# A change to a kernel

A Trainium2 kernel in Tile for eight cores. Each change is traced through the code before it is run; then its result is given, and at the end why.

## The reference

~~~python
import numpy as np
import jax
import jax.numpy as jnp
def _softmax(x, axis=-1):
    return jax.nn.softmax(x, axis=axis)
def _gelu(x):
    return jax.nn.gelu(x, approximate=True)
def _silu(x):
    return jax.nn.silu(x)
def _sigmoid(x):
    return jax.nn.sigmoid(x)
def _layernorm(x, axis=-1, eps=1e-05):
    m = jnp.mean(x, axis=axis, keepdims=True)
    v = jnp.var(x, axis=axis, keepdims=True)
    return (x - m) / jnp.sqrt(v + eps)
def _scatter_add(tgt, idx, src, axis=0):
    return tgt.at[idx].add(src)
def _segment_sum(src, seg, n):
    return jax.ops.segment_sum(src, seg, n)
kernel_name = 'mk_cond_resid_d1_seqx_r2_324d77'
def setup_float32(seed: int=0):
    np.random.seed(seed)
    _w = jnp.asarray
    def _rec_inputs():
        import jax
        import jax.numpy as jnp
        _rk = jax.random.key(0)
        x = 7.22e-05 + 1 * jax.random.normal(jax.random.fold_in(_rk, 1), (16, 512, 1024), jnp.float32)
        _lenS = 512 - jax.random.randint(jax.random.fold_in(_rk, 7), (16,), 0, max(1, 512 // 4) + 1, jnp.int32)
        _lenS2 = 512 - jax.random.randint(jax.random.fold_in(_rk, 8), (16,), 0, max(1, 512 // 4) + 1, jnp.int32)
        cond_2048 = jax.random.bernoulli(jax.random.fold_in(_rk, 11), 0.5063, (16, 1024)).astype(jnp.float32)
        return (x, cond_2048)
    x, cond_2048 = _rec_inputs()
    def _L0_cond_setup():
        import jax, jax.numpy as jnp
        import numpy as np
        NH = 8
        NEG = -1e+30
        key = jax.random.key(0)
        k1, k2, k3, k4 = jax.random.split(key, 4)
        B, D, T = (4, 512, 1024)
        x = jax.random.normal(k1, (B, D, T), dtype=jnp.float32)
        mask = jax.random.randint(k2, (B, T), 0, 2).astype(jnp.float32)
        lim = float(np.sqrt(6.0 / (D + D)))
        Wq = jax.random.uniform(k3, (D, D), dtype=jnp.float32, minval=-lim, maxval=lim)
        Wo = jax.random.uniform(k4, (D, D), dtype=jnp.float32, minval=-lim, maxval=lim)
        return {'x': x, 'mask': mask, 'Wq': Wq, 'Wo': Wo}
    _L0_cond_all = _L0_cond_setup()
    _L0_cond_in = {k: v for k, v in _L0_cond_all.items() if k in ('Wq', 'Wo')}
    del _L0_cond_all
    return {'x': x, 'cond_2048': cond_2048, 'L0_cond_Wq': _L0_cond_in['Wq'], 'L0_cond_Wo': _L0_cond_in['Wo']}
def reference_float32(x, cond_2048, L0_cond_Wq, L0_cond_Wo):
    import jax
    import jax.numpy as jnp
    def _L0_cond_ref(x, mask, Wq, Wo):
        import jax, jax.numpy as jnp
        import numpy as np
        NH = 8
        NEG = -1e+30
        B, D, T = x.shape
        dk = D // NH
        scale = 1.0 / jnp.sqrt(jnp.asarray(dk, x.dtype))
        xt = jnp.transpose(x, (0, 2, 1))
        q = xt @ Wq.T
        qh = q.reshape(B, T, NH, dk).transpose(0, 2, 1, 3)
        scores = scale * jnp.einsum('bhqd,bhkd->bhqk', qh, qh)
        cmask = mask[:, None, None, :]
        rmask = mask[:, None, :, None]
        logits = (scores * cmask + (1.0 - cmask) * NEG) * rmask
        attn = jax.nn.softmax(logits, axis=-1)
        ctx = jnp.einsum('bhqk,bhkd->bhqd', attn, qh)
        ctx = ctx.transpose(0, 2, 1, 3).reshape(B, T, D)
        out = ctx @ Wo.T
        return jnp.transpose(out, (0, 2, 1))
    x = x + _L0_cond_ref(x, cond_2048, L0_cond_Wq, L0_cond_Wo)
    return x
_drawn_inputs = setup_float32
def setup_float32(seed=0):
    import zlib
    import numpy as np
    out = dict(_drawn_inputs(seed))
    spreads = {}
    factors = {}
    for name, (base, spread) in spreads.items():
        noise = np.random.default_rng([zlib.crc32(name.encode()), seed]).standard_normal(out[name].shape)
        drawn = base * np.exp(spread * noise) if base else spread * noise
        out[name] = jnp.asarray(drawn.astype(out[name].dtype))
    for name, factor in factors.items():
        out[name] = (out[name] * factor).astype(out[name].dtype)
    return out
def setup_inputs():
    return {k: jnp.asarray(v).astype(jnp.bfloat16) for k, v in setup_float32(0).items()}
def reference(**inputs):
    out = reference_float32(**{k: v.astype(jnp.float32) for k, v in inputs.items()})
    return jax.tree.map(lambda v: v.astype(jnp.bfloat16), out)
~~~

## The kernel

This version passes the check below.

~~~python
import numpy as np
from concourse import mybir
from concourse.libnrt import get_dma_mask_from_physical, logical_to_physical_core_id
BF = mybir.dt.bfloat16
F16 = mybir.dt.float16
F32 = mybir.dt.float32
I32 = mybir.dt.int32
U16 = mybir.dt.uint16
U32 = mybir.dt.uint32
AF = mybir.ActivationFunctionType
ALU = mybir.AluOpType
AX = mybir.AxisListType
ET = mybir.EngineType
NB = 2
H = 8
DK = 64
D = 512
T = 1024
NS = 576
NSG = 641
MCOL = NSG
UCOL = 0
SCALE = 0.125
NEG = -1e30
NRC = NB * 3 * 4
TINY = 1e-30
QC = [[(0, 192), (192, 256), (448, 128)], [(0, 192), (192, 192), (384, 192)]]
TC = [[(0, 304), (304, 464), (768, 256)], [(0, 304), (304, 352), (656, 368)]]
TG = [[306, 468, 258], [306, 354, 372]]
NSW = 128
def input_shard_spec():
    return {
        "x": (("core_a", "core_b", "hbm"), None, None),
        "cond_2048": (("core_a", "core_b", "hbm"), None),
    }
def _consts():
    p = np.arange(128)
    cols = {}
    parts = []
    at = 0
    def put(name, a):
        nonlocal at
        a = np.asarray(a, dtype=np.float32)
        cols[name] = (at, at + a.shape[1])
        parts.append(a)
        at += a.shape[1]
    put("ident", np.eye(128))
    put("upper", (p[:, None] < p[None, :]))
    put("half", np.stack([np.broadcast_to(((p % 16) // 8 == h)[None, :], (128, 128)) for h in range(2)], 1).reshape(128, 256))
    put("sel", np.stack([(p[:, None] == 2 * np.arange(64)[None, :] + h) for h in range(2)], 1).reshape(128, 128))
    put("iota16", np.broadcast_to(np.arange(16)[None], (128, 16)))
    ic = np.concatenate([np.arange(36), np.arange(32, 36), [0]])
    put("iotac", np.broadcast_to(ic[None], (128, 41)))
    put("tval", p[:, None] * 8 + np.arange(8)[None])
    lim = np.zeros((128, NB, 8))
    for b in range(NB):
        for c, (t0, tw) in enumerate(TC[b]):
            t = p[:, None] * 8 + np.arange(8)[None]
            lim[:, b][(t >= t0) & (t < t0 + tw)] = QC[b][c][0] + QC[b][c][1]
    put("limit", lim.reshape(128, NB * 8))
    put("slot", np.stack([p, 128 + p, 256 + p, 384 + p, 512 + p % 64], 1))
    return np.concatenate(parts, 1).astype(np.float16), cols
def dense(tc, nc, m_in, xs, wqT, woT, ident, early, slots, open_link, link, links, out):
    HT = T // 2
    land = [slots(early[pr], 0, 2 * HT) for pr in range(2)]
    def view(core, b, half, pr):
        return out[core * NB + b].rearrange("(a p) t -> p a t", p=128)[:, 2 * pr:2 * pr + 2, half * HT:(half + 1) * HT]
    def send(b, half, y):
        open_link(f"d{b}{half}", (0, 1), land)
        cc = link[0]
        for pr in range(2):
            sems = cc.sems[7 * pr:7 * pr + 7]
            for arm in tc.SwitchCoreId([ET.Pool, ET.SP], n=NSW):
                me = arm.logical % 8
                root = logical_to_physical_core_id(arm.logical - me, arm.node_id_4)
                if me == 0:
                    cc.wait_entry_barrier(synchronizes=[])
                    nc.sync.dma_start(out=view(0, b, half, pr), in_=y[pr][:])
                    for r in range(1, 8):
                        ph = logical_to_physical_core_id(arm.logical + r, arm.node_id_4)
                        cc.wait_inc(sems[r - 1], bin(get_dma_mask_from_physical(ph, root)).count("1"), acquire=[land[pr][:, r - 1]])
                        nc.sync.dma_start(out=view(r, b, half, pr), in_=land[pr][:, r - 1].rearrange("p (a t) -> p a t", a=2))
                else:
                    mask = get_dma_mask_from_physical(int(arm) % 128, root)
                    cc.remote_dma(land[pr][:, me - 1], y[pr][:].rearrange("p a t -> p (a t)"), remote_sem=sems[me - 1], pid=root % 8, routing_id=arm.pa.rid, dma_engine_mask=mask)
    with tc.sbuf_pool(name="dense", bufs=1) as dp, tc.sbuf_pool(name="dense2", bufs=2) as d2, tc.psum_pool(name="dps", bufs=2) as ps:
        ones = dp.tile([1, 128], BF, name="d_ones")
        nc.vector.memset(ones[:], 1.0)
        for b in range(NB):
            mrow = dp.tile([1, T], BF, name="d_mrow")
            mcol = dp.tile([128, 8], BF, name="d_mcol")
            nc.sync.dma_start(out=mrow[:], in_=m_in[b:b + 1, :])
            nc.sync.dma_start(out=mcol[:], in_=m_in[b].rearrange("(a p) -> p a", p=128))
            rmask = dp.tile([128, 8], F32, name="d_rmask")
            nc.vector.tensor_copy(out=rmask[:], in_=mcol[:])
            cm = dp.tile([128, T], F32, name="d_cm")
            for i in range(2):
                mp = ps.tile([128, 512], F32, name="d_mp", tag="a")
                nc.tensor.matmul(mp[:], lhsT=ones[:], rhs=mrow[:, 512 * i:512 * i + 512], start=True, stop=True)
                nc.vector.tensor_copy(out=cm[:, 512 * i:512 * i + 512], in_=mp[:])
            bias = dp.tile([128, T], F32, name="d_bias")
            nc.vector.tensor_scalar(out=bias[:], in0=cm[:], scalar1=1.0, scalar2=-NEG, op0=ALU.subtract, op1=ALU.mult)
            qd = dp.tile([128, 4, T], BF, name="d_q")
            vd = dp.tile([128, 8, D], BF, name="d_v")
            for hp in range(4):
                for i in range(2):
                    qp = ps.tile([128, 512], F32, name="d_qp", tag="a")
                    for dt in range(4):
                        nc.tensor.matmul(qp[:], lhsT=wqT[:, dt, 128 * hp:128 * hp + 128], rhs=xs[b][:, dt, 512 * i:512 * i + 512], start=dt == 0, stop=dt == 3)
                    nc.vector.tensor_copy(out=qd[:, hp, 512 * i:512 * i + 512], in_=qp[:])
            for tt in range(8):
                vp = ps.tile([128, 512], F32, name="d_vp", tag="a")
                for dt in range(4):
                    nc.tensor.matmul(vp[:], lhsT=xs[b][:, dt, 128 * tt:128 * tt + 128], rhs=wqT[:, dt], start=dt == 0, stop=dt == 3)
                nc.vector.tensor_copy(out=vd[:, tt], in_=vp[:])
            for qt in range(8):
                if qt % 4 == 0:
                    y = [d2.tile([128, 2, HT], BF, name=f"d_y{pr}") for pr in range(2)]
                ctx = d2.tile([128, D], BF, name="d_ctx")
                for h in range(H):
                    r = slice(64 * (h % 2), 64 * (h % 2) + 64)
                    sp = ps.tile([128, 2, 512], F32, name="d_s", tag="s")
                    for i in range(2):
                        nc.tensor.matmul(sp[:, i], lhsT=qd[r, h // 2, 128 * qt:128 * qt + 128], rhs=qd[r, h // 2, 512 * i:512 * i + 512], start=True, stop=True)
                    L = d2.tile([128, T], F32, name="d_L")
                    nc.vector.scalar_tensor_tensor(out=L[:], in0=sp[:].rearrange("p a k -> p (a k)"), scalar=0.125, in1=cm[:], op0=ALU.mult, op1=ALU.mult)
                    nc.vector.tensor_tensor(out=L[:], in0=L[:], in1=bias[:], op=ALU.add)
                    nc.vector.tensor_scalar(out=L[:], in0=L[:], scalar1=rmask[:, qt:qt + 1], scalar2=None, op0=ALU.mult)
                    mx = d2.tile([128, 3], F32, name="d_mx")
                    nc.vector.reduce_max(out=mx[:, 0:1], in_=L[:], axis=AX.X)
                    nc.vector.tensor_scalar_mul(out=mx[:, 1:2], in0=mx[:, 0:1], scalar1=-1.0)
                    P = d2.tile([128, T], BF, name="d_P")
                    nc.scalar.activation(out=P[:], in_=L[:], func=AF.Exp, bias=mx[:, 1:2], accum_out=mx[:, 2:3])
                    tp = ps.tile([128, 8, 128], BF, name="d_tp", tag="t")
                    for kt in range(8):
                        nc.tensor.transpose(tp[:, kt], P[:, 128 * kt:128 * kt + 128], ident[:])
                    PT = d2.tile([128, 8, 128], BF, name="d_PT")
                    nc.scalar.copy(out=PT[:], in_=tp[:])
                    cx = ps.tile([128, 512], F32, name="d_cx", tag="a")
                    for kt in range(8):
                        nc.tensor.matmul(cx[:, 0:64], lhsT=PT[:, kt], rhs=vd[:, kt, 64 * h:64 * h + 64], start=kt == 0, stop=kt == 7)
                    rs = d2.tile([128, 1], F32, name="d_rs")
                    nc.vector.reciprocal(rs[:], mx[:, 2:3])
                    nc.vector.tensor_scalar(out=ctx[:, 64 * h:64 * h + 64], in0=cx[:, 0:64], scalar1=rs[:], scalar2=None, op0=ALU.mult)
                tp = ps.tile([128, 8, 128], BF, name="d_tp", tag="t")
                for hp in range(4):
                    nc.tensor.transpose(tp[:, hp], ctx[:, 128 * hp:128 * hp + 128], ident[:])
                cT = d2.tile([128, 4, 128], BF, name="d_cT")
                nc.scalar.copy(out=cT[:], in_=tp[:, 0:4])
                for mt in range(4):
                    op = ps.tile([128, 512], F32, name="d_op", tag="a")
                    for hp in range(4):
                        nc.tensor.matmul(op[:, 0:128], lhsT=woT[:, hp, 128 * mt:128 * mt + 128], rhs=cT[:, hp], start=hp == 0, stop=hp == 3)
                    nc.vector.tensor_tensor(out=y[mt // 2][:, mt % 2, 128 * (qt % 4):128 * (qt % 4) + 128], in0=op[:, 0:128], in1=xs[b][:, mt, 128 * qt:128 * qt + 128], op=ALU.add)
                if qt % 4 == 3:
                    send(b, qt // 4, y)
        links.close()
def kernel(tc, ins, outs):
    nc = tc.nc
    out = outs[0]
    x_in, m_in, wq_in, wo_in = ins["x"], ins["cond_2048"], ins["L0_cond_Wq"], ins["L0_cond_Wo"]
    carr, cc_cols = _consts()
    ctab = nc.inline_tensor(carr)
    from contextlib import ExitStack
    es = ExitStack()
    with es:
        recvp = es.enter_context(tc.sbuf_pool(name="recv", bufs=1))
        cp = es.enter_context(tc.sbuf_pool(name="const", bufs=1))
        fast = es.enter_context(ExitStack())
        wp = fast.enter_context(tc.sbuf_pool(name="work", bufs=1))
        xp = fast.enter_context(tc.sbuf_pool(name="xi", bufs=5))
        bp = fast.enter_context(tc.sbuf_pool(name="batch", bufs=2))
        pp = fast.enter_context(tc.sbuf_pool(name="probs", bufs=4))
        ps_s = fast.enter_context(tc.psum_pool(name="ps_s", bufs=2))
        ps_v = fast.enter_context(tc.psum_pool(name="ps_v", bufs=2))
        ps_m = fast.enter_context(tc.psum_pool(name="ps_m", bufs=2))
        NCH = NB * 6
        w0, w1, w2 = (2 * t for _, t in TC[0])
        early = [recvp.tile([128, 7 * (w0 + w1)], BF, name=f"early{pr}") for pr in range(2)]
        late = [recvp.tile([128, 7 * w2], BF, name=f"late{pr}") for pr in range(2)]
        next0 = [recvp.tile([128, 7 * 2 * TC[1][0][1]], BF, name=f"next{pr}") for pr in range(2)]
        def slots(tile, at, w):
            return tile[:, 7 * at:7 * (at + w)].rearrange("p (r w) -> p r w", r=7)
        recv = [slots(early[pr], 0, w0) for pr in range(2)] + [slots(early[pr], w0, w1) for pr in range(2)] + [slots(late[pr], 0, w2) for pr in range(2)]
        recv += [slots(next0[pr], 0, 2 * TC[1][0][1]) for pr in range(2)]
        n1, n2 = (2 * TC[1][c][1] for c in (1, 2))
        recv += [slots(early[pr], 0, n1) for pr in range(2)] + [slots(early[pr], n1, n2) for pr in range(2)]
        mk = cp.tile([128, NB, 8], BF, name="mk")
        ct = cp.tile([128, carr.shape[1]], F16, name="ct")
        xs = [cp.tile([128, 4, T], BF, name=f"x{b}") for b in range(NB)]
        wq = xp.tile([128, 4, D], BF, name="wq", tag="xi")
        wo = xp.tile([128, 4, D], BF, name="wo", tag="xi")
        with tc.manual_schedule(engines={ET.SP}):
            nc.sync.dma_start(out=mk[:], in_=m_in.rearrange("b (p j) -> p b j", j=8))
            nc.sync.dma_start(out=ct[:], in_=ctab[:, :])
            for pr in range(2):
                nc.sync.dma_start(out=xs[0][:, 2 * pr:2 * pr + 2], in_=x_in[0, 256 * pr:256 * (pr + 1), :].rearrange("(a p) t -> p a t", p=128))
                nc.sync.dma_start(out=wq[:, :, 256 * pr:256 * pr + 256], in_=wq_in.rearrange("(a p) i -> p a i", p=128)[:, :, 256 * pr:256 * pr + 256])
            for pr in range(2):
                nc.sync.dma_start(out=xs[1][:, 2 * pr:2 * pr + 2], in_=x_in[1, 256 * pr:256 * (pr + 1), :].rearrange("(a p) t -> p a t", p=128))
            nc.sync.dma_start(out=wo[:], in_=wo_in.rearrange("(a p) i -> p a i", p=128))
        def cst(name, lo=0, hi=None):
            a, b = cc_cols[name]
            return ct[:, a + lo:(b if hi is None else a + hi)]
        junk = cp.tile([128, 128], BF, name="junk")
        nc.vector.memset(junk[:].bitcast(U32), 0)
        one8 = cp.tile([128, 8], F32, name="one8")
        nc.vector.memset(one8[:], 1.0)
        onem = cp.tile([128, 128], F16, name="onem")
        nc.vector.memset(onem[:], 1.0)
        ident = cp.tile([128, 128], BF, name="ident")
        wqT = cp.tile([128, 4, D], BF, name="wqT")
        woT = cp.tile([128, 4, D], BF, name="woT")
        V = [wp.tile([128, 5, 4, 130], BF, name=f"V{b}") for b in range(NB)]
        qT = [wp.tile([128, 4, NS], BF, name=f"qT{b}") for b in range(NB)]
        oc = [wp.tile([128, 2, NS + 1, 2], BF, name=f"oc{b}") for b in range(NB)]
        def clear_pads(b):
            nc.gpsimd.memset(V[b][:, 4].rearrange("p a b -> p (a b)").bitcast(U32), 0)
        def warm(n):
            for _ in range(n):
                wt = ps_v.tile([128, 512], F32, name="wt", tag="pv")
                nc.tensor.matmul(wt[:], lhsT=junk[:, 0:128], rhs=junk[:].unsqueeze(1).to_broadcast([128, 4, 128]), start=True, stop=True)
        rcs = cp.tile([128, NRC, 2, 2], F32, name="rcs")
        nc.gpsimd.memset(rcs[:], 1.0)
        goods = cp.tile([128, NRC * 4 + 2 * NB * 8], F16, name="goods")
        cs = cp.tile([128, NB, 8], F16, name="cs")
        rowtot = cp.tile([128, NB], F16, name="rowtot")
        offs = cp.tile([128, 2, NB], F32, name="offs")
        vi = cp.tile([128, NB, 8], I32, name="vi")
        ab = cp.tile([128, 2, NB, 8], I32, name="ab")
        abf = cp.tile([128, 2, NB, 8], F16, name="abf")
        tm = cp.tile([128, NB, 8], F16, name="tm")
        gidx = [cp.tile([128, 41], U16, name=f"gidx{b}") for b in range(NB)]
        uidx = [[cp.tile([128, -(-TG[b][c] // 16)], U16, name=f"uidx{b}_{c}") for c in range(3)] for b in range(NB)]
        valid = cp.tile([128, NB, 5], F32, name="valid")
        vm = cp.tile([128, NB, 8], F16, name="vm")
        def number_slots():
            for b in range(NB):
                nc.vector.tensor_tensor_scan(out=cs[:, b], data0=one8[:], data1=mk[:, b], initial=0.0, op0=ALU.mult, op1=ALU.add)
            nc.vector.tensor_copy(out=rowtot[:], in_=cs[:, :, 7])
            off = ps_m.tile([128, 2, NB], F32, name="off", tag="m")
            nc.tensor.matmul(off[:, 0], lhsT=cst("upper"), rhs=rowtot[:], start=True, stop=True)
            nc.tensor.matmul(off[:, 1], lhsT=onem[:], rhs=rowtot[:], start=True, stop=True)
            nc.vector.tensor_tensor(out=tm[:], in0=mk[:], in1=cst("tval").unsqueeze(1).to_broadcast([128, NB, 8]), op=ALU.mult)
            nc.vector.tensor_copy(out=ident[:], in_=cst("ident"))
            nc.vector.tensor_copy(out=offs[:], in_=off[:])
            nc.vector.scalar_tensor_tensor(out=vi[:], in0=cs[:], scalar=-1.0, in1=offs[:, 0].unsqueeze(2).to_broadcast([128, NB, 8]), op0=ALU.add, op1=ALU.add)
            nc.vector.tensor_scalar(out=ab[:, 0], in0=vi[:], scalar1=4, scalar2=None, op0=ALU.arith_shift_right)
            nc.vector.tensor_scalar(out=ab[:, 1], in0=vi[:], scalar1=15, scalar2=None, op0=ALU.bitwise_and)
            nc.vector.tensor_copy(out=abf[:], in_=ab[:])
        bmr = [cp.tile([128, 8, 8, 16], F16, name=f"bmr{b}") for b in range(NB)]
        am = [cp.tile([128, 8, 41], F16, name=f"am{b}") for b in range(NB)]
        um = [cp.tile([128, 2, 128], F16, name=f"um{b}") for b in range(NB)]
        def gather_digits(b):
            bm = cp.tile([128, 8, 16], F16, name=f"bm{b}")
            nc.vector.tensor_tensor(out=bm[:], in0=cst("iota16").unsqueeze(1).to_broadcast([128, 8, 16]), in1=abf[:, 1, b].unsqueeze(2).to_broadcast([128, 8, 16]), op=ALU.is_equal)
            nc.vector.tensor_tensor(out=am[b][:], in0=cst("iotac").unsqueeze(1).to_broadcast([128, 8, 41]), in1=abf[:, 0, b].unsqueeze(2).to_broadcast([128, 8, 41]), op=ALU.is_equal)
            nc.vector.tensor_tensor(out=bm[:], in0=bm[:], in1=tm[:, b].unsqueeze(2).to_broadcast([128, 8, 16]), op=ALU.mult)
            nc.vector.tensor_copy(out=bmr[b][:], in_=bm[:].unsqueeze(2).to_broadcast([128, 8, 8, 16]))
        def gather_index_sum(b, gp):
            for j in range(8):
                nc.tensor.matmul(gp, lhsT=bmr[b][:, j].rearrange("p a c -> p (a c)"), rhs=am[b][:, j], start=j == 0, stop=j == 7)
        def output_digits(b):
            nc.vector.scalar_tensor_tensor(out=vm[:, b], in0=vi[:, b], scalar=1.0, in1=mk[:, b], op0=ALU.add, op1=ALU.mult)
            for h in range(2):
                nc.vector.tensor_tensor(out=um[b][:, h].rearrange("p (a j) -> p a j", j=8), in0=vm[:, b].unsqueeze(1).to_broadcast([128, 16, 8]), in1=cst("half", 128 * h, 128 * h + 128).rearrange("p (a j) -> p a j", j=8), op=ALU.mult)
        def gather_index_store(b, gp):
            nc.vector.tensor_copy(out=gidx[b][:], in_=gp)
        def output_index_sum(b, up):
            for h in range(2):
                nc.tensor.matmul(up, lhsT=um[b][:, h], rhs=cst("sel", 64 * h, 64 * h + 64), start=h == 0, stop=h == 1)
        def output_index_store(b, up):
            for c in range(3):
                w = uidx[b][c].shape[1]
                lo = TC[b][c][0] // 16
                top = float(QC[b][c][0] + QC[b][c][1])
                m = min(w, 64 - lo)
                if m < w:
                    nc.vector.memset(uidx[b][c][:], 0)
                nc.vector.tensor_scalar_min(out=uidx[b][c][:, 0:m], in0=up[:, lo:lo + m], scalar1=top)
        def transpose_weight(src, dst, its, acts):
            for it in its:
                tp = ps_m.tile([128, D], BF, name="tp", tag="m")
                for ot in range(4):
                    nc.tensor.transpose(tp[:, 128 * ot:128 * (ot + 1)], src[:, ot, 128 * it:128 * (it + 1)], ident[:])
                if it in acts:
                    nc.scalar.copy(out=dst[:, it], in_=tp[:])
                else:
                    nc.vector.tensor_copy(out=dst[:, it], in_=tp[:])
        xc = [None] * NB
        xsum = [cp.tile([128, 4], F32, name=f"xsum{b}") for b in range(NB)]
        xi = {}
        def interleave(b, dt, act):
            pr, e = dt // 2, dt % 2
            if e == 0:
                xi[b, pr] = xp.tile([128, T, 2], BF, name="xi", tag="xi")
            if act:
                nc.scalar.activation(out=xi[b, pr][:, :, e], in_=xs[b][:, dt], func=AF.Copy, accum_out=xsum[b][:, dt:dt + 1])
            else:
                nc.vector.tensor_scalar(out=xi[b, pr][:, :, e], in0=xs[b][:, dt], scalar1=1.0, scalar2=None, op0=ALU.mult, op1=ALU.add, accum_out=xsum[b][:, dt:dt + 1])
        def gather_x_slot(b):
            xc[b] = bp.tile([128, 2, NSG + 1, 2], BF, name="xc")
        def gather_x(b, pr):
            nc.gpsimd.indirect_copy(
                out=xc[b][:, pr, 0:NSG, :].bitcast(U32).rearrange("p a b -> p (a b)"),
                data=xi[b, pr][:].bitcast(U32).rearrange("p a b -> p (a b)"),
                idxs=gidx[b][:, 0:41], i_know_this_is_slow=True)
        def mark_valid(b):
            nc.vector.tensor_scalar(out=valid[:, b], in0=cst("slot"), scalar1=offs[:, 1, b:b + 1], scalar2=None, op0=ALU.is_lt)
        def valid_columns(b):
            nc.gpsimd.tensor_copy(out=V[b][:, 0:4, :, 0:130:129], in_=valid[:, b, 0:4].unsqueeze(2).unsqueeze(3).to_broadcast([128, 4, 4, 2]))
            for e in range(2):
                r = slice(64 * e, 64 * e + 64)
                nc.gpsimd.tensor_copy(out=V[b][r, 4, :, 129 * e:129 * e + 1], in_=valid[r, b, 4:5].unsqueeze(1).to_broadcast([64, 4, 1]))
        def vproj(b, vp, st, dts):
            for dt in dts:
                nc.tensor.matmul(vp, lhsT=xc[b][:, dt // 2, 128 * st:128 * (st + 1), dt % 2], rhs=wqT[:, dt], start=dt == 0, stop=dt == 3)
        def vstore(b, vp, st, act):
            v3 = vp.rearrange("p (h d) -> p h d", h=4)
            vld = valid[:, b, st:st + 1]
            if st < 4:
                if act:
                    nc.scalar.activation(out=V[b][:, st, :, 1:129], in_=v3, func=AF.Copy, scale=vld)
                else:
                    nc.vector.tensor_scalar(out=V[b][:, st, :, 1:129], in0=v3, scalar1=vld, scalar2=None, op0=ALU.mult)
            else:
                for e in range(2):
                    r = slice(64 * e, 64 * e + 64)
                    nc.vector.tensor_scalar(out=V[b][r, st, :, 1 + 64 * e:65 + 64 * e], in0=v3[r, :, 64 * e:64 * e + 64], scalar1=vld[r], scalar2=None, op0=ALU.mult)
        def transpose_q(b, hp, act):
            tp = ps_m.tile([128, 640], BF, name="tq", tag="m")
            for st in range(5):
                nc.tensor.transpose(tp[:, 128 * st:128 * (st + 1)], V[b][:, st, hp, 1:129], ident[:])
            if act and hp % 2 == 0:
                nc.scalar.copy(out=qT[b][:, hp, 0:512], in_=tp[:, 0:512])
            else:
                nc.vector.tensor_copy(out=qT[b][:, hp, 0:512], in_=tp[:, 0:512])
            nc.vector.tensor_copy(out=qT[b][0:64, hp, 512:576], in_=tp[0:64, 512:576])
            nc.vector.tensor_copy(out=qT[b][64:128, hp, 512:576], in_=tp[64:128, 576:640])
        def mean_column(b):
            for pr in range(2):
                nc.vector.tensor_scalar_mul(out=xc[b][:, pr, MCOL, :], in0=xsum[b][:, 2 * pr:2 * pr + 2], scalar1=1.0 / T)
        def uniform_sum(b, qm):
            for mt in range(4):
                for dt in range(4):
                    nc.tensor.matmul(qm[:, mt:mt + 1], lhsT=wqT[:, dt, 128 * mt:128 * (mt + 1)], rhs=xc[b][:, dt // 2, MCOL, dt % 2:dt % 2 + 1], start=dt == 0, stop=dt == 3)
        def uniform_rows(s, qm):
            s.ctxT = bp.tile([128, 4, s.qn + 1], BF, name="ctxTu", tag="ctxT")
            nc.vector.tensor_copy(out=s.ctxT[:, :, UCOL], in_=qm)
        class Chunk:
            def __init__(s, b, c):
                s.b, s.c = b, c
                s.q0, s.qn = QC[b][c]
                s.nt = -(-s.qn // 128)
                s.at = [ti * (s.qn - 128) for ti in range(s.nt)]
                s.kpt = min(4, 512 // s.qn)
                s.u = 1 if c == 0 else 0
                s.P = {}
                s.g = {}
                s.y = {}
                s.ctxT = None
            def units(s):
                u = [(s, hp, k0) for hp in range(4) for k0 in range(0, 4, s.kpt)]
                u.insert(2 if s.c == 0 else 0, (s, -1, 0))
                return u
        def fill(u):
            s, hp, k0 = u
            b, q0, qn = s.b, s.q0, s.qn
            sp = ps_s.tile([128, 2, 512], F32, name="s", tag="s")
            if hp < 0:
                for h, e in ((0, 0), (2, 1), (1, 0), (3, 1), (2, 0), (0, 1), (3, 0), (1, 1)):
                    r = slice(64 * e, 64 * e + 64)
                    nc.tensor.matmul(sp[r, h // 2, (h % 2) * qn:(h % 2 + 1) * qn], lhsT=qT[b][r, h, 512:576], rhs=qT[b][r, h, q0:q0 + qn], start=True, stop=True)
                P = pp.tile([128, 4, qn], BF, name="P4", bufs=2)
                nc.scalar.activation(out=P[:].rearrange("p (a b) q -> p a (b q)", a=2), in_=sp[:, :, 0:2 * qn], func=AF.Exp, scale=SCALE)
                s.P4 = P
            else:
                for kt in range(s.kpt):
                    for e in range(2):
                        r = slice(64 * e, 64 * e + 64)
                        nc.tensor.matmul(sp[:, e, kt * qn:(kt + 1) * qn], lhsT=qT[b][r, hp, 128 * (k0 + kt):128 * (k0 + kt + 1)], rhs=qT[b][r, hp, q0:q0 + qn], start=True, stop=True)
                P = pp.tile([128, 2, s.kpt, qn], BF, name="P", tag="P")
                nc.scalar.activation(out=P[:].rearrange("p e k q -> p e (k q)"), in_=sp[:, :, 0:s.kpt * qn], func=AF.Exp, scale=SCALE)
                s.P[hp, k0] = P
        def pv(s, hp):
            b = s.b
            o2 = ps_v.tile([128, 2, 130], F32, name="pv", tag="pv")
            s.cn = getattr(s, "cn", {})
            cn = s.cn[hp] = bp.tile([128, 2, 2, DK], BF, name="cn")
            rc = rcs[:, (b * 3 + s.c) * 4 + hp]
            nt, w = s.nt, 128
            for ti in range(nt):
                o = s.at[ti]
                for e in range(2):
                    for kt in range(5):
                        src = s.P[hp, kt // s.kpt * s.kpt][:, e, kt % s.kpt, o:o + w] if kt < 4 else s.P4[:, hp, o:o + w]
                        nc.tensor.matmul(o2[0:w, ti, 65 * e:65 * e + 65], lhsT=src, rhs=V[b][:, kt, hp, 65 * e:65 * e + 65], start=kt == 0, stop=kt == 4)
            nc.vector.reciprocal(rc[:, 0:nt], o2[0:w, 0:nt, 0:130:129])
            nc.vector.tensor_tensor(out=cn[0:w, 0:nt], in0=o2[0:w, 0:nt, 1:129].rearrange("p t (e d) -> p t e d", e=2), in1=rc[:, 0:nt].unsqueeze(3).to_broadcast([w, nt, 2, DK]), op=ALU.mult)
        def tail(s, hp):
            if s.ctxT is None:
                s.ctxT = bp.tile([128, 4, s.qn], BF, name="ctxT", tag=f"ctxT")
            tp = ps_m.tile([128, s.qn], BF, name="tc", tag="m")
            for ti in range(s.nt):
                nc.tensor.transpose(tp[:, s.at[ti]:s.at[ti] + 128], s.cn[hp][:, ti].rearrange("p e d -> p (e d)"), ident[:])
            nc.vector.tensor_copy(out=s.ctxT[:, hp, s.u:], in_=tp[:])
        def wo_proj(s, pr):
            b, c, q0, qn = s.b, s.c, s.q0, s.qn
            t0, tw = TC[b][c]
            op = ps_m.tile([128, 2, qn + s.u], F32, name="op", tag="m")
            for e in range(2):
                for hp in range(4):
                    nc.tensor.matmul(op[:, e], lhsT=woT[:, hp, 256 * pr + 128 * e:256 * pr + 128 * e + 128], rhs=s.ctxT[:, hp], start=hp == 0, stop=hp == 3)
            nc.vector.tensor_copy(out=oc[b][:, pr, 1 + q0 - s.u:1 + q0 + qn, :].rearrange("p q e -> p e q"), in_=op[:])
            g = bp.tile([128, TG[b][c], 2], BF, name=f"g{b}{c}", tag="g", bufs=2)
            nc.gpsimd.indirect_copy(
                out=g[:].bitcast(U32).rearrange("p a b -> p (a b)"),
                data=oc[b][:, pr, 0:1 + q0 + qn].bitcast(U32).rearrange("p a b -> p (a b)"),
                idxs=uidx[b][c][:], i_know_this_is_slow=True)
            s.g[pr] = g
        def finish(s, pr, parts):
            b, c = s.b, s.c
            t0, tw = TC[b][c]
            y = s.y.get(pr)
            if y is None:
                y = s.y[pr] = bp.tile([128, 2, tw], BF, name=f"y{b}{c}", tag="y", bufs=3)
            for a in parts:
                eng = nc.vector if pr == 0 else nc.gpsimd
                eng.tensor_tensor(out=y[:, a], in0=xs[b][:, 2 * pr + a, t0:t0 + tw], in1=s.g[pr][:, 0:tw, a], op=ALU.add)
            if parts[-1] == 1:
                ship((s.b * 3 + s.c) * 2 + pr, s.b, s.c, pr, y)
        def out_view(core, b, c, pr):
            t0, tw = TC[b][c]
            return out[core * NB + b].rearrange("(a p) t -> p a t", p=128)[:, 2 * pr:2 * pr + 2, t0:t0 + tw]
        link = [None, None]
        links = es.enter_context(ExitStack())
        def open_link(n, ks, land=None):
            links.close()
            link[0] = links.enter_context(tc.collective(replica_groups=[list(range(8))], shared_outs=[recv[k] for k in ks] if land is None else land, sems=7 * len(ks), stream=f"s{n}"))
            link[1] = ks[0]
        def ship(k, b, c, pr, y):
            yf = y[:].rearrange("p a t -> p (a t)")
            cc, sems = link[0], link[0].sems[7 * (k - link[1]):7 * (k - link[1]) + 7]
            for arm in tc.SwitchCoreId([ET.Pool, ET.SP], n=NSW):
                me = arm.logical % 8
                root = logical_to_physical_core_id(arm.logical - me, arm.node_id_4)
                if me == 0:
                    cc.wait_entry_barrier(synchronizes=[])
                    nc.sync.dma_start(out=out_view(0, b, c, pr), in_=y[:])
                    for r in range(1, 8):
                        ph = logical_to_physical_core_id(arm.logical + r, arm.node_id_4)
                        cc.wait_inc(sems[r - 1], bin(get_dma_mask_from_physical(ph, root)).count("1"), acquire=[recv[k][:, r - 1]])
                        nc.sync.dma_start(out=out_view(r, b, c, pr), in_=recv[k][:, r - 1].rearrange("p (a t) -> p a t", a=2))
                else:
                    mask = get_dma_mask_from_physical(int(arm) % 128, root)
                    cc.remote_dma(recv[k][:, me - 1], yf, remote_sem=sems[me - 1], pid=root % 8, routing_id=arm.pa.rid, dma_engine_mask=mask)
        with tc.manual_schedule(engines={ET.PE, ET.DVE, ET.Activation, ET.Pool}):
            clear_pads(0)
            open_link(0, range(8))
            warm(6)
            number_slots()
            warm(8)
            gather_digits(0)
            gp = ps_m.tile([128, 41], F32, name="gp", tag="m")
            gather_index_sum(0, gp[:])
            gather_index_store(0, gp[:])
            interleave(0, 0, True)
            interleave(0, 1, True)
            gather_x_slot(0)
            gather_x(0, 0)
            transpose_weight(wq, wqT, (0, 1), (1,))
            interleave(0, 2, True)
            interleave(0, 3, False)
            gather_x(0, 1)
            for b in range(NB):
                mark_valid(b)
                if b == 1:
                    clear_pads(1)
                valid_columns(b)
            warm(5)
            chunks = [Chunk(b, c) for b in range(NB) for c in range(3)]
            units = [u for s in chunks for u in s.units()]
            va = [ps_s.tile([128, 2, 512], F32, name="s", tag="s") for _ in range(2)]
            vps = [va[st // 2][:, st % 2] for st in range(4)]
            gather_digits(1)
            for b in range(NB):
                output_digits(b)
            vproj(0, vps[0], 0, (0, 1))
            transpose_weight(wq, wqT, (2,), (2,))
            vproj(0, vps[1], 1, (0, 1))
            transpose_weight(wq, wqT, (3,), ())
            v4 = ps_m.tile([128, D], F32, name="vp", tag="m")
            vps.append(v4[:])
            for st in range(2, 5):
                vproj(0, vps[st], st, (0, 1))
            misc = ps_v.tile([128, 256], F32, name="misc", tag="pv")
            gp, ups, qmp = misc[:, 0:41], [misc[:, 64 + 64 * b:128 + 64 * b] for b in range(NB)], misc[:, 192:196]
            gather_index_sum(1, gp)
            interleave(1, 0, True)
            interleave(1, 1, False)
            gather_index_store(1, gp)
            mean_column(0)
            gather_x_slot(1)
            gather_x(1, 0)
            interleave(1, 2, True)
            interleave(1, 3, False)
            gather_x(1, 1)
            for st in range(5):
                vproj(0, vps[st], st, (2, 3))
            for b in range(NB):
                output_index_sum(b, ups[b])
            uniform_sum(0, qmp)
            for st in range(5):
                vstore(0, vps[st], st, st in (0, 2, 3))
            vq = ps_v.tile([128, 512], F32, name="vq", tag="pv")
            vproj(1, vq[:], 0, (0, 1))
            extra = {}
            def place(i, f):
                extra.setdefault(i, []).append(f)
            for hp in range(4):
                transpose_q(0, hp, True)
            uniform_rows(chunks[0], qmp)
            for b in range(NB):
                output_index_store(b, ups[b])
            fill(units[0])
            vproj(1, vq[:], 0, (2, 3))
            vstore(1, vq[:], 0, False)
            def vpiece(st):
                vp = ps_m.tile([128, D], F32, name="vp", tag="m")
                vproj(1, vp[:], st, range(4))
                vstore(1, vp[:], st, False)
            def uniform1():
                qp = ps_m.tile([128, 8], F32, name="qp", tag="m")
                uniform_sum(1, qp[:, 0:4])
                uniform_rows(chunks[3], qp[:, 0:4])
            place(1, lambda: transpose_weight(wo, woT, (0, 1), ()))
            place(3, lambda: transpose_weight(wo, woT, (2, 3), ()))
            for st in range(1, 5):
                place(5 + 2 * st, lambda st=st: vpiece(st))
            place(5, lambda: mean_column(1))
            for hp, at in enumerate((20, 22, 22, 23)):
                place(at, lambda hp=hp: transpose_q(1, hp, False))
            place(25, uniform1)
            later, after, soon = {}, {}, {}
            done = set()
            for i, (s, hp, k0) in enumerate(units):
                if 0 < i + 1 < len(units):
                    fill(units[i + 1])
                for f in soon.pop(i, []):
                    f()
                for f in extra.pop(i, []):
                    f()
                for f in after.pop(i, []):
                    f()
                for f in later.pop(i, []):
                    f()
                if hp >= 0 and k0 + s.kpt >= 4:
                    ok = max(i, units.index((s, -1, 0)))
                    after.setdefault(ok + 1, []).append(lambda s=s, h=hp: pv(s, h))
                    later.setdefault(ok + 3, []).append(lambda s=s, h=hp: tail(s, h))
                    if hp == 3:
                        later.setdefault(ok + 4, []).append(lambda s=s: wo_proj(s, 0))
                        later.setdefault(ok + 4, []).append(lambda s=s: wo_proj(s, 1))
                        soon.setdefault(ok + 5, []).append(lambda s=s: finish(s, 0, (0, 1)))
                        soon.setdefault(ok + 5, []).append(lambda s=s: finish(s, 1, (0, 1)))
                        if s.b == 1 and s.c < 2:
                            later.setdefault(ok + 7, []).append(lambda k=8 + 2 * s.c: open_link(k, (k, k + 1)))
            for i in sorted(after):
                for f in after[i]:
                    f()
            for i in sorted(set(later) | set(soon)):
                for f in soon.get(i, []) + later.get(i, []):
                    f()
            mm = cp.tile([128, NB, 8], F32, name="mm")
            nc.vector.tensor_tensor(out=mm[:], in0=mk[:], in1=mk[:], op=ALU.mult)
            g0 = NRC * 4
            nc.vector.tensor_tensor(out=goods[:, g0:g0 + 16], in0=mm[:].rearrange("p b j -> p (b j)"), in1=mk[:].rearrange("p b j -> p (b j)"), op=ALU.is_equal)
            nc.vector.tensor_tensor(out=goods[:, g0 + 16:g0 + 32], in0=cst("limit"), in1=vm[:].rearrange("p b j -> p (b j)"), op=ALU.is_ge)
            nc.vector.tensor_scalar(out=goods[:, 0:NRC * 4], in0=rcs[:].rearrange("p n t e -> p (n t e)"), scalar1=TINY, scalar2=None, op0=ALU.is_ge)
            count = cp.tile([128, 1], F32, name="count")
            nc.vector.reduce_sum(out=count[:], in_=goods[:], axis=AX.X)
            count16 = cp.tile([128, 1], F16, name="count16")
            nc.vector.tensor_copy(out=count16[:], in_=count[:])
            total = ps_m.tile([128, 1], F32, name="total", tag="m")
            nc.tensor.matmul(total[:], lhsT=onem[:], rhs=count16[:], start=True, stop=True)
            bad = cp.tile([128, 1], F32, name="bad")
            nc.vector.tensor_scalar(out=bad[:], in0=total[:], scalar1=float(128 * goods.shape[1]), scalar2=None, op0=ALU.is_lt)
        links.close()
        bads = cp.tile([128, 8, 1], F32, name="bads")
        with tc.collective(replica_groups=[list(range(8))], shared_outs=[bads[:]], sems=1, stream="bad") as cb:
            inc = cb.remote_dma_broadcast_einops(bads[:], bad[:], remote_sem=cb.sems[0], repeat="R p f -> S p R f")
            cb.wait_inc(cb.sems[0], inc, acquire=[bads[:]])
        anybad = cp.tile([128, 1], F32, name="anybad")
        nc.vector.reduce_sum(out=anybad[:], in_=bads[:].rearrange("p r f -> p (r f)"), axis=AX.X)
        anyi = cp.tile([128, 1], I32, name="anyi")
        nc.vector.tensor_copy(out=anyi[:], in_=anybad[:])
        fast.close()
        flag = nc.values_load(anyi[0:1, 0:1], min_val=0, max_val=8)
        with tc.If(flag > 0):
            dense(tc, nc, m_in, xs, wqT, woT, ident, early, slots, open_link, link, links, out)
~~~

## The check

Each version is built for the chip and then run in the instruction-level simulator with its race detector on. The run must end, and the outputs must be finite and agree with the reference within bounds. A version can fail by a data race, a semaphore race, a deadlock, NaN or inf, wrong values, a read of memory that it has not written, or a refusal by the build. The simulator fills memory that was never written with NaN and refuses most reads of bytes that still belong to an earlier tile. Tile gives a tile its slot at its first write; tiles of one tag take their slots in the order in which the code first writes them, while other ready work may be reordered; a deadlock over slots is found when the kernel is built.

## Change 1, to the kernel above

~~~diff
--- before.py
+++ after.py
@@ -20,7 +20,7 @@
 NSG = 641
 MCOL = NSG
 UCOL = 0
-SCALE = 0.125
+SCALE = 0.5
 NEG = -1e30
 NRC = NB * 3 * 4
 TINY = 1e-30
~~~

### Trace

1. The diff has one hunk. The module constant `SCALE` goes from 0.125 to 0.5. It is read in `fill` only, twice, as the immediate `scale=SCALE` of the two Exp activations. No tile, PSUM bank, semaphore, pool tag, shape or index depends on it. `dense` does not read it: it writes `scalar=0.125` literally.

2. Is the operand legal, and does any ordering move? The Trainium skill's ScalarE page gives ACTIVATE as `func(scale * in + bias)` with the scale as an immediate; 0.5 is as legal as 0.125. No instruction is added or removed, so waits, slots and remote writes of the fast path are what they were. Only the branch `flag > 0` could respond to data, so the numbers must be followed.

3. What does the reference need? `scale = 1.0 / jnp.sqrt(dk)` with dk = 512 // 8 = 64, so 1/8 = 0.125. The scores in `fill` come from `qT`, which is filled by `transpose_q` from `V`, and `V` is xc times `wqT` times the 0/1 validity. `wqT` is copied from transposes of `wq` with no factor. Is there a compensating 1/4 elsewhere? `vstore` scales by `valid` only, `pv` divides by the row sum, and `transpose_q` copies. None compensates, so the logits of the fast path are four times the reference's.

4. How large are the logits? Wq is uniform on ±sqrt(6/1024) = ±0.0765, variance 0.00195; times 512 inputs of variance 1 gives q entries of variance about 1. A query meets itself as key: |q|² is about 64, standard deviation about 12. Off the diagonal the dot product has standard deviation about 8.
   At 0.125: diagonal about 8, exp about 2980; about 512 others of mean exp(0.5), together about 840. The diagonal weight is near 0.78 and varies much by row.
   At 0.5: diagonal about 32, exp about 8e13; the others have deviation 4, together of order 1e6. The diagonal weight is practically 1.

5. Does anything overflow? Float32 overflows at exponent about 88.7, needing |q|² above 177, over nine deviations out. bf16 in `P` has the same exponent range. `P4` likewise. The padding slots have q = 0, giving exp(0) = 1 against zero rows of `V`; a padded query's denominator is the count of valid keys, near 512. So `reciprocal` sees positive finite values: no NaN or inf is expected.

6. Does the fallback repair the result? `goods` requires each `rcs` at least `TINY` = 1e-30. A row fails when its sum exceeds 1e30 = exp(69.1), so |q|² above about 138. If even one such row exists, `bad` reaches every core through the broadcast, `flag` is positive, and `dense` with its literal 0.125 rewrites the output correctly. The population is 16 batches × about 512 valid tokens × 8 heads = about 65,000. The spread of |q|² (a 64×512 weight block makes the q entries correlated) gives an effective 57 degrees of freedom scaled by 1.125; 138 is then about 4.7 deviations after a cube-root transform, probability about 1e-6, expected count about 0.07. The other two guards, `mm` against `mk` and `limit` against `vm`, do not depend on `SCALE`. The fallback is therefore probably not taken, though it cannot be excluded.

7. How far off is the fast output? Half the positions have mask 1. There ctx becomes q itself, while the reference gives a mix in which roughly a fifth to a third of the weight is elsewhere. ctx is off by 0.2 to 0.3 of unit variance, and Wo has the same variance as Wq, so the output is off by about 0.2 to 0.3 rms beside an output of about 1.3. That is far above bf16 rounding. Masked positions use `uniform_rows`, which has no scale, and stay right.

8. Weighing: no race, hang, build or unwritten-read path is touched. What stands is the softmax temperature wrong by four on the fast path, giving finite values well off at about half of the columns. The one escape is a row with sum above 1e30 steering every core into `dense`, estimated at under one in ten. The forecast is wrong values.

Verdict before the run: it gives wrong values (chance of passing: 8 in 100).

### Result

The version gave wrong values.

~~~text
AssertionError: relative error 1.779117e-01 > 2e-2
assert 0.17791167844775424 < 0.02
~~~

## Why change 1 failed

Another version passed the same check. Against the failing version:

~~~diff
--- before.py
+++ after.py
@@ -23,7 +23,7 @@
 SCALE = 0.5
 NEG = -1e30
 NRC = NB * 3 * 4
-TINY = 1e-30
+TINY = 1e-3
 QC = [[(0, 192), (192, 256), (448, 128)], [(0, 192), (192, 192), (384, 192)]]
 TC = [[(0, 304), (304, 464), (768, 256)], [(0, 304), (304, 352), (656, 368)]]
 TG = [[306, 468, 258], [306, 354, 372]]
~~~

`SCALE = 0.5` is read only by the two Exp activations in `fill`. The reference needs 1/sqrt(64) = 0.125, and nothing between `qT` and `pv` divides the extra factor of four out again. Every fast-path softmax is therefore taken at four times the reference's logits. A self-score rises from about 8 to about 32, so the diagonal weight goes from roughly 0.78 to practically 1. The values stay finite and their sums stay below 1e30, so `rcs` stays above `TINY = 1e-30`, `flag` stays 0, and the wrong output stands. The message reports it as 0.1779 against 2e-2.

The repair's one hunk sets `TINY = 1e-3`. A row sum above 1000 now clears its entry in `goods`. A sum near exp(32), about 8e13, does so at once, one such row on any core being enough. `bads` carries it to every core, and `dense`, with its literal `scalar=0.125`, rewrites the output. The fast path is as wrong as before: the repair hides its result behind the fallback and does not cure the scale.

The deciding rule comes from the code, the reference's `scale` against `SCALE`; the Trainium skill's ScalarE page adds that an ACTIVATE computes `func(scale * in + bias)`. By that arithmetic a chip would give the same wrong values.

The trace in hindsight. Step 3 decided it, by looking for a compensating 1/4 and finding none. Step 6 found the only escape, the `TINY` guard into `dense`, and that is exactly the door the passing version opens. Its recount holds: 1e30 is exp(69.1), so |q|² must pass 138. Step 6's 0.07 expected rows and step 7's error size rest on assumed distributions. The result settles only that the guard did not rescue the output. For the size, 0.2 to 0.3 beside 1.3 holds at the wrong half of the columns; with the other half right and of rms about 1, the ratio over the whole output is about 0.12 to 0.18. The reported 0.178 fits its upper end if the figure is an rms ratio over the whole output, which the message does not say. No second fault was named.

To carry over. When a change alters a constant of a fast path that has a guarded exact fallback, compare the constant with the reference, then work out with real magnitudes whether the guard would trip; a pass may come from the fallback alone.
